# A change to a kernel

A Trainium2 kernel in raw Bass for eight cores. Each change is traced through the code before it is run; then its result is given, and at the end why.

## The inputs

From the reference program:

~~~python
kernel_name = 'mk_sandwich_d1_jaxref_4096_957ae6'
~~~

The reference program's inputs, by name, type and shape, before any split over the cores:

~~~text
L0_attn_u: float32 [4, 4096, 4096]
L0_attn_Lambda_ri: float32 [64, 2]
L0_attn_p_ri: float32 [64, 2]
L0_attn_q_ri: float32 [64, 2]
L0_attn_Vc_ri: float32 [64, 64, 2]
L0_attn_Ct_ri: float32 [1, 64, 2]
L0_attn_Bp: float32 [64, 1]
L0_attn_D: float32 [1]
L0_attn_log_step: float32 [1]
L0_ffn_gate_qweight: int32 [512, 11008]
L0_ffn_gate_scales: float32 [32, 11008]
L0_ffn_gate_qzeros: int32 [32, 1376]
L0_ffn_gate_g_idx: int32 [4096]
L0_ffn_up_qweight: int32 [512, 11008]
L0_ffn_up_scales: float32 [32, 11008]
L0_ffn_up_qzeros: int32 [32, 1376]
L0_ffn_up_g_idx: int32 [4096]
L0_ffn_down_qweight: int32 [1376, 4096]
L0_ffn_down_scales: float32 [86, 4096]
L0_ffn_down_qzeros: int32 [86, 512]
L0_ffn_down_g_idx: int32 [11008]
~~~

## The kernel

This version passes the check below. Parts that the changes do not touch are left out, as marked.

~~~python
import numpy as np
import ml_dtypes
import concourse.bass as bass
import concourse.mybir as mybir
from concourse.bass_utils import run_bass_kernel_spmd
F32 = mybir.dt.float32
BF16 = mybir.dt.bfloat16
U16 = mybir.dt.uint16
AF = mybir.ActivationFunctionType
ALU = mybir.AluOpType
P = 128
D = 4096
TOK = 2048
NT = TOK // P
INTER = 11008
NCH = INTER // P
EPS = 1e-5
NPL = 4
NG = 8
NBANK = 5
GB = [5, 6, 3, 4]
UB = [0, 1, 2, 7]
XSB = 7
NGRP = 22
RING = 4
NMG = 8
NKB = 11
TGW = 16384
UNITS = [(mg, kb) for mg in range(NMG) for kb in range(NKB)]
REM = [(0, 0), (2, 0), (0, 1), (2, 1), (1, 0), (1, 1)]
def inter_order():
    out = []
    for c in range(NCH):
        p = np.arange(P)
        if c < 80:
            kb, r = divmod(c, 8)
            s, h = divmod(r, 2)
            out.append(1024 * kb + 8 * p + 4 * h + s)
        else:
            third, nib = REM[c - 80]
            out.append(10240 + 2 * (128 * third + p) + nib)
    return np.concatenate(out)
def build_program():
    nc = bass.Bass("TRN2", target_bir_lowering=False)
    def dram_in(name, shape, dt):
        return nc.dram_tensor(name, list(shape), dt, kind="ExternalInput")
    x_h = dram_in("x", [TOK, D], F32)
# ... lines 48 to 50 left out
    tan_h = dram_in("tan", [2, 2048], F32)
    tab128_h = dram_in("tab128", [P, 544], F32)
    tab32_h = dram_in("tab32", [32, 608], F32)
    idb_h = dram_in("idb", [P, P], BF16)
    zero_h = dram_in("zero", [1, P], BF16)
    qw_h = {m: dram_in("qw" + m, [NCH, P, 1024], U16) for m in "gu"}
    sc_h = {m: dram_in("sc" + m, [NCH, D], F32) for m in "gu"}
# ... lines 58 to 64 left out
    out_h = nc.dram_tensor("out", [TOK, D], F32, kind="ExternalOutput")
    x1_h = nc.dram_tensor("x1_scr", [TOK, D], F32, kind="Internal")
    kpad_h = nc.dram_tensor("kpad_scr", [4224], BF16, kind="Internal")
    zc_h = {m: nc.dram_tensor("zc_" + m, [NCH, D], U16, kind="Internal") for m in "gu"}
    zcd_h = nc.dram_tensor("zc_d", [NCH, D], U16, kind="Internal")
    hs_h = nc.dram_tensor("h_scr", [4, P, NCH, 512], BF16, kind="Internal")
    wd_h = nc.dram_tensor("wd_scr", [NMG, P, NCH, 512], BF16, kind="Internal")
    base = (nc.sbuf_base + 31) // 32 * 32
    top = nc.sbuf_top
    def sba(name, shape, dt, at):
        nbytes = int(np.prod(shape[1:])) * mybir.dt.size(dt)
        assert at % 32 == 0 and base + at + nbytes <= top, (name, at, nbytes)
        return nc.alloc_sbuf_tensor_at(name, list(shape), dt, offset=base + at)
    def run(start, end):
        cur = [start]
        def place(name, shape, dt):
            at = (cur[0] + 31) // 32 * 32
            cur[0] = at + int(np.prod(shape[1:])) * mybir.dt.size(dt)
            assert cur[0] <= end, (name, cur[0], end)
            return sba(name, shape, dt, at)
        return place
    XT = 3936
    R0 = XT + 131072
    keep = run(0, XT)
    ident = keep("ident", [P, P], BF16)
    ssm = keep("ssm_s", [P, 12], F32)
    eps_t = keep("eps_t", [P, 1], F32)
    mv1, mv2, mv3, mv4 = (keep(f"mv{i}", [P, 2 * NT], F32) for i in (1, 2, 3, 4))
# ... lines 93 to 99 left out
    xt = sba("xt", [P, 65536], BF16, XT)
    xps = xt[:].ap[0][0]
    def xt_ap(col, dims):
        return bass.AP(xt[:].tensor, xt[:].offset + col, [[xps, P]] + dims)
    def ubf(c):
        return xt[:, 3 * TGW + c * 512 + 256:3 * TGW + c * 512 + 384]
    def uT(c):
        return xt[:, 3 * TGW + c * 512 + 384:3 * TGW + c * 512 + 512]
    pa = run(XT, XT + 32768)
    tan = pa("tan_s", [P, 2048], F32)
    dd = pa("dd", [P, 2048], F32)
# ... lines 111 to 143 left out
    toep = sba("toep", [P, D], BF16, R0)
    xb = [sba(f"xb{i}", [P, D], F32, R0 + 8192 + 16384 * i) for i in range(3)]
    yb = sba("yb", [P, D], F32, R0 + 57344)
    x1n = [sba(f"x1n{i}", [P, 1024], BF16, R0 + 73728 + 2048 * i) for i in range(2)]
# ... lines 148 to 168 left out
    xrow = [sba("xrow0", [P, D], F32, R0 + 40960), sba("xrow1", [P, D], F32, XT + 120832)]
    ring = [sba(f"ring{i}", [P, 2048], BF16, R0 + 57344 + 4096 * i) for i in range(RING)]
    pbank = [nc.psum_tensor(f"pb{i}", [P, 512], F32).__enter__() for i in range(8)]
    def pbf(i):
        return pbank[i][:].bitcast(BF16)
    def colap(t, off, dims, rows=P):
        a = t[:]
        return bass.AP(a.tensor, a.offset + off, [[a.ap[0][0], rows]] + dims)
    def twice(t, n):
        return colap(t, 0, [[0, 2], [1, n]])
    sems = {}
    for nm in ["d_par", "d_tn0", "d_tn1", "d_tn2", "d_tn3", "d_tab", "d_id", "d_z", "d_zst", "d_kp", "d_t0", "d_t1", "d_t2", "d_t3",
               "d_x00", "d_x01", "d_x10", "d_x11", "d_x20", "d_x21",
               "d_x1s0", "d_x1s1",
               "d_g0", "d_g1", "d_u0", "d_u1", "d_wl", "d_wst", "d_hst",
               "d_hl0", "d_hl1", "d_hl2", "d_hl3",
               "d_r0", "d_r1", "d_r2", "d_r3", "d_xw0", "d_xw1",
               "d_o0", "d_o1", "d_o2", "d_o3",
               "p_a", "p_u", "p_conv", "p_xs", "p_g", "p_up", "p_d",
               "v_seq", "v_a", "v_dd", "v_vec", "v_rec", "v_z", "v_s1", "v_y", "v_s2", "v_x1", "v_s3",
               "v_wg", "v_wu", "v_wd", "v_h", "v_s4", "v_f",
               "a_seq", "a_a", "a_s1", "a_un", "a_uT", "a_r2", "a_nbx", "a_x1n", "a_xt",
               "a_silu", "a_ev", "a_f"]:
        sems[nm] = nc.alloc_semaphore(name=nm)
    for q in range(NGRP):
        sems[f"d_h{q}"] = nc.alloc_semaphore(name=f"d_h{q}")
    S = type("S", (), sems)
    d_x = [[S.d_x00, S.d_x01], [S.d_x10, S.d_x11], [S.d_x20, S.d_x21]]
    d_tn = [S.d_tn0, S.d_tn1, S.d_tn2, S.d_tn3]
    d_t = [S.d_t0, S.d_t1, S.d_t2, S.d_t3]
    d_x1s = [S.d_x1s0, S.d_x1s1]
    d_w = {"g": [S.d_g0, S.d_g1], "u": [S.d_u0, S.d_u1]}
    d_hl = [S.d_hl0, S.d_hl1, S.d_hl2, S.d_hl3]
    d_r = [S.d_r0, S.d_r1, S.d_r2, S.d_r3]
# ... lines 203 to 208 left out
    def W(eng, tag, sem, val):
        if val <= 0 or seen.get((tag, sem.name), 0) >= val:
            return
        seen[(tag, sem.name)] = val
        eng.wait_ge(sem, val)
    def n_g(t, g):
        return NG * t + NG - g
    def tg_outer(m, i):
        return (m == "g" and i == 0) or (m == "u" and i == NCH - 1)
    def n_plane(m, i, s):
        if s == NPL - 1:
            return 7 * i + 7
        return 7 * i + (4 + s if tg_outer(m, i) else 1 + s)
    def n_bank(m, i, tg):
        if tg_outer(m, i) and tg < 3:
            return 7 * i + tg + 1
        return 7 * i + 4 + tg
    def n_wgrp(M, q):
        return 25 * M + (25 if q == NGRP - 1 else q + 1)
    def n_obank(M, tt):
        return 25 * M + 22 + tt
    def extra(i):
        return 1 <= i <= 6
    def units_by(i):
        return min(len(UNITS), i + 1 + min(i, 6))
    blk = nc.Block().__enter__()
    @blk.sync
    def _(sy):
        sy.dma_start(out=ssm[:], in_=sp_h.ap()).then_inc(S.d_par, 16)
        sy.dma_start(out=vct[:], in_=vct_h.ap()).then_inc(S.d_par, 16)
        sy.dma_start(out=bp[:], in_=bp_h.ap()).then_inc(S.d_par, 16)
        for p in range(4):
            sy.dma_start(out=tan[0:64, 512 * p:512 * p + 512],
                         in_=bass.AP(tan_h, 512 * p, [[0, 64], [1, 512]])
                         ).then_inc(d_tn[p], 16)
        sy.dma_start(out=tab128[:], in_=tab128_h.ap()).then_inc(S.d_tab, 16)
        sy.dma_start(out=tab32[:], in_=tab32_h.ap()).then_inc(S.d_tab, 16)
        sy.dma_start(out=ident[:], in_=idb_h.ap()).then_inc(S.d_id, 16)
        sy.dma_start(out=bass.AP(kpad_h, 0, [[P, 1], [1, P]]),
                     in_=zero_h.ap()).then_inc(S.d_kp, 16)
        def load_x(t):
            for h in range(2):
                sy.dma_start(out=xb[t % 3][:, 2048 * h:2048 * h + 2048],
                             in_=bass.AP(x_h, t * P * D + 2048 * h, [[D, P], [1, 2048]])
                             ).then_inc(d_x[t % 3][h], 16)
        load_x(0)
        for m in "gu":
            sy.dma_start(out=zs[m][:], in_=zq_h[m].ap()).then_inc(S.d_z, 16)
        sy.dma_start(out=zsd[:], in_=zqd_h.ap()).then_inc(S.d_z, 16)
        load_x(1)
        sy.wait_ge(S.v_a, 5)
        sy.dma_start(out=bass.AP(kpad_h, P, [[P, 32], [1, P]]),
                     in_=ktb[:]).then_inc(S.d_kp, 16)
        sy.wait_ge(S.d_kp, 32)
        for k in range(4):
            sy.dma_start(out=toep[:, 1024 * k:1024 * k + 1024],
                         in_=bass.AP(kpad_h, 1 + 1024 * k, [[1, P], [1, 1024]])
                         ).then_inc(d_t[k], 16)
        load_x(2)
        def store_x1(t, h):
            sy.wait_ge(S.v_x1, 4 * t + 2 * h + 2)
            sy.dma_start(out=bass.AP(x1_h, t * P * D + 2048 * h, [[D, P], [1, 2048]]),
                         in_=xb[t % 3][:, 2048 * h:2048 * h + 2048]
                         ).then_inc(d_x1s[h], 16)
        def load_w(m, i):
            W(sy, "sy", v_w[m], NPL * (i - 1))
            ds = d_w[m][i % 2]
            sy.dma_start(out=qw[m][i % 2][:],
                         in_=bass.AP(qw_h[m], i * P * 1024, [[1024, P], [1, 1024]])
                         ).then_inc(ds, 16)
            sy.dma_start(out=sc[m][i % 2][:],
                         in_=bass.AP(sc_h[m], i * D, [[512, 8], [0, 16], [1, 512]])
                         ).then_inc(ds, 16)
            sy.dma_start(out=zz[m][i % 2][:],
                         in_=bass.AP(zc_h[m], i * D, [[512, 8], [0, 16], [1, 512]])
                         ).then_inc(ds, 16)
        sy.wait_ge(S.v_z, 3)
        for m in "gu":
            sy.dma_start(out=bass.AP(zc_h[m], 0, [[32, P], [D, NCH], [1, 32]]),
                         in_=zu[m][:]).then_inc(S.d_zst, 16)
        sy.dma_start(out=bass.AP(zcd_h, 0, [[2752, P], [1, 2752]]),
                     in_=zud[:]).then_inc(S.d_zst, 16)
        for m_ in range(NT):
            store_x1(m_, 0)
            store_x1(m_, 1)
            if m_ + 3 < NT:
                for h in range(2):
                    sy.wait_ge(d_x1s[h], 16 * (m_ + 1))
                sy.wait_ge(S.a_x1n, 4 * m_ + 4)
                load_x(m_ + 3)
            if m_ == NT - 3:
                sy.wait_ge(S.d_zst, 48)
                for h in range(2):
                    sy.wait_ge(d_x1s[h], 16 * (m_ + 1))
                sy.wait_ge(S.a_x1n, 4 * m_ + 4)
                load_w("g", 0)
            if m_ == NT - 2:
                for h in range(2):
                    sy.wait_ge(d_x1s[h], 16 * (m_ + 1))
                sy.wait_ge(S.a_x1n, 4 * m_ + 4)
                load_w("u", 0)
        for h in range(2):
            sy.wait_ge(d_x1s[h], 16 * NT)
        sy.wait_ge(S.a_x1n, 4 * NT)
        def load_unit(u):
            mg, kb = UNITS[u]
            sy.dma_start(out=qd[:], in_=bass.AP(qd_h, (mg * NKB + kb) * P * 1024,
                                                [[1024, P], [1, 1024]])
                         ).then_inc(S.d_wl, 16)
            if kb < 10:
                at = 8 * kb * D + 512 * mg
                sy.dma_start(out=sd[:, 0:512],
                             in_=bass.AP(sd_h, at, [[D, 8], [0, 16], [1, 512]])
                             ).then_inc(S.d_wl, 16)
                sy.dma_start(out=zd[:, 0:512],
                             in_=bass.AP(zcd_h, at, [[D, 8], [0, 16], [1, 512]])
                             ).then_inc(S.d_wl, 16)
                return
            for k, third in enumerate((0, 2, 1)):
                at = (80 + 2 * third) * D + 512 * mg
                sy.dma_start(out=sd[:, 512 * k:512 * k + 512],
                             in_=bass.AP(sd_h, at, [[D, 2], [0, 64], [1, 512]])
                             ).then_inc(S.d_wl, 16)
                sy.dma_start(out=zd[:, 512 * k:512 * k + 512],
                             in_=bass.AP(zcd_h, at, [[D, 2], [0, 64], [1, 512]])
                             ).then_inc(S.d_wl, 16)
        def store_unit(u):
            mg, kb = UNITS[u]
            n = 8 if kb < 10 else 6
            sy.wait_ge(S.v_wd, NPL * (u + 1))
            sy.dma_start(out=bass.AP(wd_h, mg * P * NCH * 512 + 8 * kb * 512,
                                     [[NCH * 512, P], [1, 512 * n]]),
                         in_=wdo[:, 0:512 * n]).then_inc(S.d_wst, 16)
        def store_h(i):
            sy.wait_ge(S.v_h, 4 * i + 4)
            sy.dma_start(out=bass.AP(hs_h, 512 * i, [[NCH * 512, P], [P * NCH * 512, 4], [1, 512]]),
                         in_=hT[:].rearrange("p (a b) -> p a b", a=4)).then_inc(S.d_hst, 16)
        def load_ring(n):
            M, q = divmod(n, NGRP)
            if n >= RING:
                W(sy, "sy", S.p_d, n_wgrp((n - RING) // NGRP, (n - RING) % NGRP))
            wide = min(4, NCH - 4 * q) * 512
            sy.dma_start(out=ring[n % RING][:, 0:wide],
                         in_=bass.AP(wd_h, (M % NMG) * P * NCH * 512 + q * 2048,
                                     [[NCH * 512, P], [1, wide]])
                         ).then_inc(d_r[n % RING], 16)
        def load_h(b, q):
            wide = min(4, NCH - 4 * q) * 512
            sy.dma_start(out=hb[:, q * 2048:q * 2048 + wide],
                         in_=bass.AP(hs_h, b * P * NCH * 512 + q * 2048,
                                     [[NCH * 512, P], [1, wide]])
                         ).then_inc(d_h[q], 16)
# ... lines 361 to 388 left out
        for tg in range(1, 4):
# ... lines 390 to 394 left out
                load_h(b + 1, k - 7 * NGRP)
    @blk.gpsimd
    def _(g):
        for h in range(2):
            g.wait_ge(d_x1s[h], 16 * NT)
        g.wait_ge(S.p_up, 7 * NCH)
        g.wait_ge(S.v_h, 4 * NCH)
        g.wait_ge(S.d_wst, 16 * len(UNITS))
        def load_xrow(j):
            g.dma_start(out=xrow[j % 2][:], in_=bass.AP(x1_h, j * P * D, [[D, P], [1, D]])
                        ).then_inc(d_xw[j % 2], 16)
        load_xrow(0)
        load_xrow(1)
        for j in range(NT):
            for h in range(2):
                g.wait_ge(S.v_f, 2 * j + h + 1)
                g.dma_start(out=bass.AP(out_h, j * P * D + 2048 * h, [[D, P], [1, 2048]]),
                            in_=orow[j % 4][:, 2048 * h:2048 * h + 2048]
                            ).then_inc(d_o[j % 4], 16)
            if j + 2 < NT:
                load_xrow(j + 2)
        for tt in range(4):
            g.wait_ge(d_o[tt], 128)
    @blk.scalar
    def _(sc_):
# ... lines 420 to 425 left out
        sc_.activation(out=step[:], in_=ssm[:, 10:11], func=AF.Exp).then_inc(S.a_a, 1)
# ... lines 427 to 430 left out
        def norm_u(t):
            nonlocal seq
            sc_.wait_ge(S.v_s1, t + 1)
            sc_.activation(out=r1[:, t:t + 1], in_=mv1[:, 2 * t + 1:2 * t + 2], func=AF.Ln,
                           bias=eps_t[:, 0:1]).then_inc(S.a_seq, 1)
            seq += 1
            sc_.wait_ge(S.a_seq, seq)
            sc_.activation(out=r1[:, t:t + 1], in_=r1[:, t:t + 1], func=AF.Exp,
                           scale=-0.5).then_inc(S.a_seq, 1)
            seq += 1
            sc_.wait_ge(S.a_seq, seq)
            sc_.mul(b1[:, t:t + 1], nm1[:, t:t + 1], r1[:, t:t + 1]).then_inc(S.a_seq, 1)
            seq += 1
            sc_.mul(s1[:, t:t + 1], ssm[:, 11:12], r1[:, t:t + 1]).then_inc(S.a_s1, 1)
            sc_.wait_ge(S.a_seq, seq)
            W(sc_, "a", S.p_u, NG * t)
            for h in (1, 0):
                sc_.activation(out=xt_ap(3 * TGW + 383 + 8192 * h, [[512, 16], [-1, 128]]),
                               in_=xb[t % 3][:, 2048 * h:2048 * h + 2048].rearrange(
                                   "p (a b) -> p a b", a=16),
                               func=AF.Identity, scale=r1[:, t:t + 1],
                               bias=b1[:, t:t + 1]).then_inc(S.a_un, 1)
        def copy_u(t, g):
            W(sc_, "a", S.p_u, n_g(t, g))
            if t > 0:
                W(sc_, "a", S.p_conv, n_g(t - 1, g))
            sc_.activation(out=xt_ap(3 * TGW + 4 * g * 512 + 384, [[512, 4], [1, 128]]),
                           in_=pbf(5 + g % 2)[:, 0:512].rearrange("p (a b) -> p a b", a=4),
                           func=AF.Identity).then_inc(S.a_uT, 1)
        def copy_x(t, s):
            sc_.wait_ge(S.p_xs, 4 * t + s + 1)
            W(sc_, "a", S.d_zst, 48)
            if t == NT - 2:
                W(sc_, "a", S.p_u, NG * NT)
            if t == NT - 1:
                W(sc_, "a", S.p_conv, NG * NT)
            sc_.activation(out=xt_ap((t // 4) * TGW + s * 512 + (t % 4) * 128,
                                     [[2048, 8], [1, 128]]),
                           in_=pbf(XSB).rearrange("p (a b) -> p a b", a=8),
                           func=AF.Identity).then_inc(S.a_xt, 1)
        def scale_y(t):
            nonlocal seq
            sc_.wait_ge(S.v_s2, t + 1)
            sc_.activation(out=r2[:, t:t + 1], in_=mv2[:, 2 * t + 1:2 * t + 2], func=AF.Ln,
                           bias=eps_t[:, 0:1]).then_inc(S.a_seq, 1)
            seq += 1
            sc_.wait_ge(S.a_seq, seq)
            sc_.activation(out=r2[:, t:t + 1], in_=r2[:, t:t + 1], func=AF.Exp,
                           scale=-0.5).then_inc(S.a_r2, 1)
            sc_.wait_ge(S.a_r2, t + 1)
            sc_.mul(nbx[:, t:t + 1], nm2[:, t:t + 1], r2[:, t:t + 1]).then_inc(S.a_nbx, 1)
        def norm_x1(t):
            nonlocal seq
            sc_.wait_ge(S.v_s3, t + 1)
            sc_.activation(out=r3[:, t:t + 1], in_=mv3[:, 2 * t + 1:2 * t + 2], func=AF.Ln,
                           bias=eps_t[:, 0:1]).then_inc(S.a_seq, 1)
            seq += 1
            sc_.wait_ge(S.a_seq, seq)
            sc_.activation(out=r3[:, t:t + 1], in_=r3[:, t:t + 1], func=AF.Exp,
                           scale=-0.5).then_inc(S.a_seq, 1)
            seq += 1
            sc_.wait_ge(S.a_seq, seq)
            sc_.mul(b3[:, t:t + 1], nm3[:, t:t + 1], r3[:, t:t + 1]).then_inc(S.a_seq, 1)
            seq += 1
            sc_.wait_ge(S.a_seq, seq)
        def part_x1(t, q):
            W(sc_, "a", S.p_xs, 4 * t + q - 1)
            sc_.activation(out=x1n[q % 2][:], in_=xb[t % 3][:, 1024 * q:1024 * q + 1024],
                           func=AF.Identity, scale=r3[:, t:t + 1],
                           bias=b3[:, t:t + 1]).then_inc(S.a_x1n, 1)
        norm_u(0)
        for g in range(NG - 1, -1, -1):
            copy_u(0, g)
        for t in range(NT + 1):
            if t >= 1:
                scale_y(t - 1)
            if t + 1 < NT:
                norm_u(t + 1)
            more = t + 1 < NT
            if more:
                copy_u(t + 1, 7)
                copy_u(t + 1, 6)
            if t >= 1:
                norm_x1(t - 1)
                part_x1(t - 1, 0)
                part_x1(t - 1, 1)
            if more:
                copy_u(t + 1, 5)
                copy_u(t + 1, 4)
            if t >= 1:
                copy_x(t - 1, 0)
                part_x1(t - 1, 2)
            if more:
                copy_u(t + 1, 3)
            if t >= 1:
                copy_x(t - 1, 1)
                part_x1(t - 1, 3)
            if more:
                copy_u(t + 1, 2)
            if t >= 1:
                copy_x(t - 1, 2)
            if more:
                copy_u(t + 1, 1)
            if t >= 1:
                copy_x(t - 1, 3)
            if more:
                copy_u(t + 1, 0)
        for i in range(NCH):
            for tg in range(4):
                sc_.wait_ge(S.p_g, n_bank("g", i, tg))
                W(sc_, "a", S.v_h, 4 * (i - 1) + tg + 1)
                sc_.activation(out=silu[tg][:], in_=pbank[GB[tg]][:],
                               func=AF.Silu).then_inc(S.a_silu, 1)
        for b in range(4):
            for mg in range(NMG):
                M = b * NMG + mg
                banks = GB if M % 2 == 0 else UB
                for tt in range(4):
                    sc_.wait_ge(S.p_d, n_obank(M, tt))
                    if M == 0:
                        W(sc_, "a", S.p_up, 7 * NCH)
# ... lines 552 to 579 left out
    def _(v):
        seq = 0
        def self_tick(inst):
            nonlocal seq
            inst.then_inc(S.v_seq, 1)
            seq += 1
# ... lines 586 to 609 left out
        def p22(i):
            return colap(pr4[i], 0, [[2, 2], [1, 2]])
# ... lines 612 to 630 left out
        def stats_x(t):
            for h in range(2):
                v.wait_ge(d_x[t % 3][h], 16 * (t // 3 + 1))
                for k in range(4 * h, 4 * h + 4):
                    self_tick(v.bn_stats(out=st1[t % 2][:, 6 * k:6 * k + 6],
                                         in_=xb[t % 3][:, 512 * k:512 * k + 512]))
            v.wait_ge(S.v_seq, seq)
            self_tick(v.bn_aggr(out=mv1[:, 2 * t:2 * t + 2], in_=st1[t % 2][:]))
            v.wait_ge(S.v_seq, seq)
            v.tensor_scalar(out=nm1[:, t:t + 1], in0=mv1[:, 2 * t:2 * t + 1], scalar1=-1.0,
                            scalar2=None, op0=ALU.mult).then_inc(S.v_s1, 1)
# ... lines 642 to 654 left out
        def kc(k):
            return colap(kk, k, [[8, 32]])
# ... lines 657 to 726 left out
        def stats_y(t):
            v.wait_ge(S.v_seq, seq)
            self_tick(v.bn_aggr(out=mv2[:, 2 * t:2 * t + 2], in_=st2[t % 2][:]))
            v.wait_ge(S.v_seq, seq)
            v.tensor_scalar(out=nm2[:, t:t + 1], in0=mv2[:, 2 * t:2 * t + 1], scalar1=-1.0,
                            scalar2=None, op0=ALU.mult).then_inc(S.v_s2, 1)
# ... lines 733 to 749 left out
        def take_y(t):
            v.wait_ge(S.a_s1, t + 1)
            for g in range(NG - 1, -1, -1):
                n = n_g(t, g)
                cut = yb[:, 512 * g:512 * g + 512]
                v.wait_ge(S.p_conv, n)
                v.scalar_tensor_tensor(out=cut, in0=xb[t % 3][:, 512 * g:512 * g + 512],
                                       scalar=s1[:, t:t + 1],
                                       in1=pbank[(n - 1) % NBANK][:],
                                       op0=ALU.mult, op1=ALU.add).then_inc(S.v_y, 1)
                v.wait_ge(S.v_y, n)
                self_tick(v.bn_stats(out=st2[t % 2][:, 6 * g:6 * g + 6], in_=cut))
        def pair(t, at=0):
            return t[:, at:at + 1024].rearrange("p (a b) -> p a b", a=2)
        def unpack(out, src, s):
            self_tick(v.tensor_scalar(out=out, in0=src, scalar1=4 * s, scalar2=15,
                                      op0=ALU.logical_shift_right, op1=ALU.bitwise_and))
# ... lines 767 to 825 left out
        def make_h(i):
            if i > 0:
                v.wait_ge(S.d_hst, 16 * i)
            for tg in range(4):
                v.wait_ge(S.a_silu, 4 * i + tg + 1)
                v.wait_ge(S.p_up, n_bank("u", i, tg))
                v.tensor_tensor(out=hT[:, 512 * tg:512 * tg + 512], in0=silu[tg][:],
                                in1=pbank[UB[tg]][:], op=ALU.mult).then_inc(S.v_h, 1)
# ... lines 834 to 857 left out
        for b in range(4):
            for mg in range(NMG):
                M = b * NMG + mg
# ... lines 861 to 881 left out
    def _(te):
# ... lines 883 to 887 left out
        for p in range(4):
            te.wait_ge(S.v_rec, p + 1)
            for l0 in range(4 * p, 4 * p + 4):
                o = pbank[0][:, 16 * l0:16 * l0 + 16]
                te.matmul(o, rr[:, P * l0:P * l0 + P], vr2[:], start=True, stop=False)
                inst = te.matmul(o, dr[:, P * l0:P * l0 + P], vd2[:], start=False, stop=True)
        inst.then_inc(S.p_a, 1)
        te.wait_ge(S.d_tab, 32)
        te.wait_ge(S.v_a, 3)
        te.matmul(pbank[2][0:32, 0:256], aa[0][:], tab128[:, 32:288], start=True, stop=False)
        te.matmul(pbank[2][0:32, 0:256], aa[1][:], tab128[:, 288:544], start=False,
                  stop=True).then_inc(S.p_a, 1)
        te.wait_ge(S.v_a, 4)
        for k, gk in enumerate((0, 1, 2, 2)):
            inst = te.matmul(pbank[3][0:32, 0:P], tab32[:, 32 * gk:32 * gk + 32],
                             m12[:, P * k:P * k + P], start=(k == 0), stop=(k == 3))
        inst.then_inc(S.p_a, 1)
        te.wait_ge(S.d_id, 16)
        def turn_u(t, g):
            W(te, "p", S.a_un, 2 * t + (1 if g >= 4 else 2))
            W(te, "p", S.a_uT, n_g(t, g) - 2)
            for k in range(4):
                inst = te.transpose(pbf(5 + g % 2)[:, P * k:P * k + P], ubf(4 * g + k), ident[:])
            inst.then_inc(S.p_u, 1)
        def turn_x(t, s):
            W(te, "p", S.a_x1n, 4 * t + s + 1)
            W(te, "p", S.a_xt, 4 * t + s)
            for k in range(8):
                at = 4 * (k % 2) + k // 2
                inst = te.transpose(pbf(XSB)[:, P * k:P * k + P],
                                    x1n[s % 2][:, at:at + 1017:8], ident[:])
            inst.then_inc(S.p_xs, 1)
        def conv(t, g):
            n = n_g(t, g)
            bank = pbank[(n - 1) % NBANK]
            W(te, "p", S.v_y, n - NBANK)
            for c in range(4 * g - 1, -1, -1):
                W(te, "p", S.a_uT, n_g(t, c // 4))
                for k in range((4 * g - c + 3) // 8 + 1):
                    W(te, "p", d_t[k], 16)
                te.matmul(bank[:], uT(c), toep[:, P * (4 * g - c):P * (4 * g - c) + 512],
                          start=(c == 4 * g - 1), stop=False)
            for k in range(4):
                W(te, "p", S.a_uT, n_g(t, g))
                inst = te.matmul(bank[:, P * k:512], uT(4 * g + k), toep[:, 0:512 - P * k],
                                 start=(g == 0 and k == 0), stop=(k == 3))
            inst.then_inc(S.p_conv, 1)
        for g in range(NG - 1, -1, -1):
            turn_u(0, g)
        for t in range(NT):
            more = t + 1 < NT
            conv(t, 7)
            conv(t, 6)
            if more:
                turn_u(t + 1, 7)
            conv(t, 5)
            if more:
                turn_u(t + 1, 6)
            conv(t, 4)
            if more:
                turn_u(t + 1, 5)
            for g in (3, 2, 1, 0):
                conv(t, g)
                if more and g > 0:
                    turn_u(t + 1, g + 1)
                if t >= 1 and g > 0:
                    turn_x(t - 1, 3 - g)
            if more:
                turn_u(t + 1, 1)
            if t >= 1:
                turn_x(t - 1, 3)
            if more:
                turn_u(t + 1, 0)
        def mm(m, i, s, c, tg):
            bank = pbank[(GB if m == "g" else UB)[tg]]
            return te.matmul(bank[:], wt[m][:, P * c:P * c + P],
                             xt[:, TGW * tg + 512 * c:TGW * tg + 512 * c + 512],
                             start=(c == 0), stop=(c == 31))
        def product(m, i):
            free, gone = (S.a_silu, 4 * (i - 1)) if m == "g" else (S.v_h, 4 * (i - 1))
            for c in range(32):
                W(te, "p", v_w[m], NPL * i + c // 8 + 1)
                for tg in range(4):
                    if c == 0 and i > 0:
                        W(te, "p", free, gone + tg + 1)
                    inst = mm(m, i, c // 8, c, tg)
                    if c == 31 or (c % 8 == 7 and tg == 3):
                        inst.then_inc(p_c[m], 1)
        def product_by_bank(m, i, tg):
            if i > 0:
                W(te, "p", S.a_silu if m == "g" else S.v_h, 4 * (i - 1) + tg + 1)
            for c in range(32):
                W(te, "p", v_w[m], NPL * i + c // 8 + 1)
                inst = mm(m, i, c // 8, c, tg)
                if c == 31 or (c % 8 == 7 and tg == 3):
                    inst.then_inc(p_c[m], 1)
        te.wait_ge(S.v_y, NG * NT)
        for tg in range(3):
            te.wait_ge(S.a_xt, 16 * tg + 16)
            product_by_bank("g", 0, tg)
        for s in range(4):
            turn_x(NT - 1, s)
        te.wait_ge(S.a_xt, 64)
        product_by_bank("g", 0, 3)
        product("u", 0)
        for i in range(1, NCH):
            product("g", i)
            if i < NCH - 1:
                product("u", i)
        for tg in range(4):
            product_by_bank("u", NCH - 1, tg)
        n = 0
        for b in range(4):
            for mg in range(NMG):
                M = b * NMG + mg
# ... lines 1003 to 1046 left out
    at = 2 * np.pi * (l0[:, None] * j1[None, :]) / 4096
# ... lines 1048 to 1050 left out
_NC_CACHE = {}
def layout_gate(qweight, scales, qzeros, order):
    q = np.ascontiguousarray(qweight[:, order]).view(np.uint16)
    q = q.reshape(4, P, NCH, P, 2).transpose(2, 1, 4, 0, 3)
    s = scales[:, order].reshape(4, 8, NCH, P).transpose(2, 1, 0, 3)
    main = np.ascontiguousarray(qzeros[:, 0:1280]).view(np.uint16)
    main = main.reshape(4, 8, 10, 4, 32, 2).transpose(1, 0, 3, 2, 5, 4).reshape(P, 20, 32)
    tail = np.ascontiguousarray(qzeros[:, 1280:1376]).view(np.uint8)
    tail = tail.reshape(4, 8, 3, 4, 32).transpose(1, 0, 3, 2, 4).reshape(P, 3, 32)
    tail = tail[:, [0, 2, 1], :].astype(np.uint16)
    z = np.concatenate([main, tail], axis=1)
    return (np.ascontiguousarray(q).reshape(NCH, P, 1024),
            np.ascontiguousarray(s).reshape(NCH, D), np.ascontiguousarray(z).reshape(P, 736))
def layout_down(qweight, qzeros):
    main = np.ascontiguousarray(qweight[0:1280]).view(np.uint16)
    main = main.reshape(10, P, NMG, 512, 2).transpose(2, 0, 1, 4, 3)
    tail = np.ascontiguousarray(qweight[1280:1376]).view(np.uint8).reshape(96, D, 4)
    tail = np.ascontiguousarray(tail.transpose(0, 2, 1)).reshape(3, P, NMG, 512)
    low = np.ascontiguousarray(np.stack([tail[0], tail[1]], axis=-1)).view(np.uint16)[..., 0]
    high = tail[2].astype(np.uint16)
    tail = np.stack([low, high], axis=2).transpose(1, 0, 2, 3)[:, None]
    q = np.concatenate([main, tail], axis=1)
    z = np.ascontiguousarray(qzeros).view(np.uint16)
    return np.ascontiguousarray(q).reshape(NMG, NKB, P, 1024), z.reshape(P, 688)
def kernel(**inputs):
# ... lines 1076 to 1081 left out
    def arr(name, dt, shape):
        return np.ascontiguousarray(np.asarray(inputs[name]).reshape(shape), dt)
# ... lines 1084 to 1096 left out
    order = inter_order()
    base = {"ssm": ssm, "vct": vct, "bp": arr("L0_attn_Bp", np.float32, (64, 1)),
            "tan": tan, "tab128": tab128, "tab32": tab32,
            "idb": np.eye(P).astype(ml_dtypes.bfloat16),
            "zero": np.zeros((1, P), ml_dtypes.bfloat16)}
    for m, name in (("g", "gate"), ("u", "up")):
        q, s, z = layout_gate(arr(f"L0_ffn_{name}_qweight", np.int32, (512, INTER)),
# ... lines 1104 to 1114 left out
    return np.concatenate(outs, axis=0).reshape(4, 4096, 4096)
~~~

## The check

Each version is built for the chip and then run in the instruction-level simulator with its race detector on. The run must end, and the outputs must be finite and agree with the reference within bounds. A version can fail by a data race, a semaphore race, a deadlock, NaN or inf, wrong values, a read of memory that it has not written, or a refusal by the build. The simulator fills memory that was never written with NaN and refuses most reads of bytes that still belong to an earlier tile.

## Change 1, to the kernel above

~~~diff
--- before.py
+++ after.py
@@ -17,10 +17,11 @@
 EPS = 1e-5
 NPL = 4
 NG = 8
-NBANK = 5
+NBANK = 8
 GB = [5, 6, 3, 4]
 UB = [0, 1, 2, 7]
-XSB = 7
+PIECE = [(24, 32), (16, 24), (8, 16), (4, 8), (0, 4)]
+PIECE_OF = [next(p for p, (lo, hi) in enumerate(PIECE) if lo <= c < hi) for c in range(32)]
 NGRP = 22
 RING = 4
 NMG = 8
@@ -51,7 +52,6 @@
     tan_h = dram_in("tan", [2, 2048], F32)
     tab128_h = dram_in("tab128", [P, 544], F32)
     tab32_h = dram_in("tab32", [32, 608], F32)
-    idb_h = dram_in("idb", [P, P], BF16)
     zero_h = dram_in("zero", [1, P], BF16)
     qw_h = {m: dram_in("qw" + m, [NCH, P, 1024], U16) for m in "gu"}
     sc_h = {m: dram_in("sc" + m, [NCH, D], F32) for m in "gu"}
@@ -86,7 +86,6 @@
     XT = 3936
     R0 = XT + 131072
     keep = run(0, XT)
-    ident = keep("ident", [P, P], BF16)
     ssm = keep("ssm_s", [P, 12], F32)
     eps_t = keep("eps_t", [P, 1], F32)
     mv1, mv2, mv3, mv4 = (keep(f"mv{i}", [P, 2 * NT], F32) for i in (1, 2, 3, 4))
@@ -101,10 +100,13 @@
     xps = xt[:].ap[0][0]
     def xt_ap(col, dims):
         return bass.AP(xt[:].tensor, xt[:].offset + col, [[xps, P]] + dims)
-    def ubf(c):
-        return xt[:, 3 * TGW + c * 512 + 256:3 * TGW + c * 512 + 384]
+    UB0, UT0 = 3 * TGW + 2 * D, 3 * TGW + 3 * D
     def uT(c):
-        return xt[:, 3 * TGW + c * 512 + 384:3 * TGW + c * 512 + 512]
+        return xt[:, UT0 + P * c:UT0 + P * c + P]
+    def x1T(tg, c):
+        if tg < 3:
+            return xt[:, TGW * tg + 512 * c:TGW * tg + 512 * c + 512]
+        return xt_ap(3 * TGW + P * c, [[D, 4], [1, P]])
     pa = run(XT, XT + 32768)
     tan = pa("tan_s", [P, 2048], F32)
     dd = pa("dd", [P, 2048], F32)
@@ -169,25 +171,24 @@
     xrow = [sba("xrow0", [P, D], F32, R0 + 40960), sba("xrow1", [P, D], F32, XT + 120832)]
     ring = [sba(f"ring{i}", [P, 2048], BF16, R0 + 57344 + 4096 * i) for i in range(RING)]
     pbank = [nc.psum_tensor(f"pb{i}", [P, 512], F32).__enter__() for i in range(8)]
-    def pbf(i):
-        return pbank[i][:].bitcast(BF16)
     def colap(t, off, dims, rows=P):
         a = t[:]
         return bass.AP(a.tensor, a.offset + off, [[a.ap[0][0], rows]] + dims)
     def twice(t, n):
         return colap(t, 0, [[0, 2], [1, n]])
     sems = {}
-    for nm in ["d_par", "d_tn0", "d_tn1", "d_tn2", "d_tn3", "d_tab", "d_id", "d_z", "d_zst", "d_kp", "d_t0", "d_t1", "d_t2", "d_t3",
+    for nm in ["d_par", "d_tn0", "d_tn1", "d_tn2", "d_tn3", "d_tab", "d_z", "d_zst", "d_kp", "d_t0", "d_t1", "d_t2", "d_t3",
                "d_x00", "d_x01", "d_x10", "d_x11", "d_x20", "d_x21",
-               "d_x1s0", "d_x1s1",
+               "d_s00", "d_s01", "d_s10", "d_s11", "d_s20", "d_s21",
                "d_g0", "d_g1", "d_u0", "d_u1", "d_wl", "d_wst", "d_hst",
                "d_hl0", "d_hl1", "d_hl2", "d_hl3",
                "d_r0", "d_r1", "d_r2", "d_r3", "d_xw0", "d_xw1",
                "d_o0", "d_o1", "d_o2", "d_o3",
-               "p_a", "p_u", "p_conv", "p_xs", "p_g", "p_up", "p_d",
+               "d_ut0", "d_ut1", "d_ut2", "d_ut3", "d_ut4", "d_xt0", "d_xt1", "d_xt2", "d_xt3",
+               "p_a", "p_conv", "p_g", "p_up", "p_d",
                "v_seq", "v_a", "v_dd", "v_vec", "v_rec", "v_z", "v_s1", "v_y", "v_s2", "v_x1", "v_s3",
                "v_wg", "v_wu", "v_wd", "v_h", "v_s4", "v_f",
-               "a_seq", "a_a", "a_s1", "a_un", "a_uT", "a_r2", "a_nbx", "a_x1n", "a_xt",
+               "a_seq", "a_a", "a_s1", "a_un", "a_r2", "a_nbx", "a_x1n",
                "a_silu", "a_ev", "a_f"]:
         sems[nm] = nc.alloc_semaphore(name=nm)
     for q in range(NGRP):
@@ -196,7 +197,9 @@
     d_x = [[S.d_x00, S.d_x01], [S.d_x10, S.d_x11], [S.d_x20, S.d_x21]]
     d_tn = [S.d_tn0, S.d_tn1, S.d_tn2, S.d_tn3]
     d_t = [S.d_t0, S.d_t1, S.d_t2, S.d_t3]
-    d_x1s = [S.d_x1s0, S.d_x1s1]
+    d_ut = [S.d_ut0, S.d_ut1, S.d_ut2, S.d_ut3, S.d_ut4]
+    d_xt = [S.d_xt0, S.d_xt1, S.d_xt2, S.d_xt3]
+    d_x1s = [[S.d_s00, S.d_s01], [S.d_s10, S.d_s11], [S.d_s20, S.d_s21]]
     d_w = {"g": [S.d_g0, S.d_g1], "u": [S.d_u0, S.d_u1]}
     d_hl = [S.d_hl0, S.d_hl1, S.d_hl2, S.d_hl3]
     d_r = [S.d_r0, S.d_r1, S.d_r2, S.d_r3]
@@ -243,19 +246,20 @@
                          ).then_inc(d_tn[p], 16)
         sy.dma_start(out=tab128[:], in_=tab128_h.ap()).then_inc(S.d_tab, 16)
         sy.dma_start(out=tab32[:], in_=tab32_h.ap()).then_inc(S.d_tab, 16)
-        sy.dma_start(out=ident[:], in_=idb_h.ap()).then_inc(S.d_id, 16)
         sy.dma_start(out=bass.AP(kpad_h, 0, [[P, 1], [1, P]]),
                      in_=zero_h.ap()).then_inc(S.d_kp, 16)
-        def load_x(t):
-            for h in range(2):
-                sy.dma_start(out=xb[t % 3][:, 2048 * h:2048 * h + 2048],
-                             in_=bass.AP(x_h, t * P * D + 2048 * h, [[D, P], [1, 2048]])
-                             ).then_inc(d_x[t % 3][h], 16)
-        load_x(0)
         for m in "gu":
             sy.dma_start(out=zs[m][:], in_=zq_h[m].ap()).then_inc(S.d_z, 16)
         sy.dma_start(out=zsd[:], in_=zqd_h.ap()).then_inc(S.d_z, 16)
-        load_x(1)
+        def turn_u(t, p):
+            lo, hi = PIECE[p]
+            W(sy, "sy", S.a_un, 2 * t + (1 if lo >= 16 else 2))
+            W(sy, "sy", S.p_conv, n_g(t - 1, lo // 4))
+            sy.dma_start(out=xt_ap(UT0 + P * lo, [[P, hi - lo], [1, P]]),
+                         in_=xt[:, UB0 + P * lo:UB0 + P * hi],
+                         transpose=True).then_inc(d_ut[p], 16)
+        for p in range(5):
+            turn_u(0, p)
         sy.wait_ge(S.v_a, 5)
         sy.dma_start(out=bass.AP(kpad_h, P, [[P, 32], [1, P]]),
                      in_=ktb[:]).then_inc(S.d_kp, 16)
@@ -264,12 +268,21 @@
             sy.dma_start(out=toep[:, 1024 * k:1024 * k + 1024],
                          in_=bass.AP(kpad_h, 1 + 1024 * k, [[1, P], [1, 1024]])
                          ).then_inc(d_t[k], 16)
-        load_x(2)
-        def store_x1(t, h):
-            sy.wait_ge(S.v_x1, 4 * t + 2 * h + 2)
-            sy.dma_start(out=bass.AP(x1_h, t * P * D + 2048 * h, [[D, P], [1, 2048]]),
-                         in_=xb[t % 3][:, 2048 * h:2048 * h + 2048]
-                         ).then_inc(d_x1s[h], 16)
+        def turn_x(t, q):
+            sy.wait_ge(S.a_x1n, 4 * t + q + 1)
+            W(sy, "sy", S.d_zst, 48)
+            if t == NT - 2:
+                for p in range(5):
+                    W(sy, "sy", d_ut[p], 16 * NT)
+            if t == NT - 1:
+                W(sy, "sy", S.p_conv, NG * NT)
+            if t < 12:
+                to = xt_ap((t // 4) * TGW + q * 512 + (t % 4) * P, [[2048, 8], [1, P]])
+            else:
+                to = xt_ap(3 * TGW + (t % 4) * D + q * P, [[512, 8], [1, P]])
+            sy.dma_start(out=to,
+                         in_=x1n[q % 2][:].rearrange("p (a b) -> p a b", a=8),
+                         transpose=True).then_inc(d_xt[q], 16)
         def load_w(m, i):
             W(sy, "sy", v_w[m], NPL * (i - 1))
             ds = d_w[m][i % 2]
@@ -288,27 +301,31 @@
                          in_=zu[m][:]).then_inc(S.d_zst, 16)
         sy.dma_start(out=bass.AP(zcd_h, 0, [[2752, P], [1, 2752]]),
                      in_=zud[:]).then_inc(S.d_zst, 16)
-        for m_ in range(NT):
-            store_x1(m_, 0)
-            store_x1(m_, 1)
-            if m_ + 3 < NT:
+        for t in range(NT):
+            if t == NT - 1:
                 for h in range(2):
-                    sy.wait_ge(d_x1s[h], 16 * (m_ + 1))
-                sy.wait_ge(S.a_x1n, 4 * m_ + 4)
-                load_x(m_ + 3)
-            if m_ == NT - 3:
-                sy.wait_ge(S.d_zst, 48)
-                for h in range(2):
-                    sy.wait_ge(d_x1s[h], 16 * (m_ + 1))
-                sy.wait_ge(S.a_x1n, 4 * m_ + 4)
+                    sy.wait_ge(d_x1s[1][h], 16 * 5)
                 load_w("g", 0)
-            if m_ == NT - 2:
-                for h in range(2):
-                    sy.wait_ge(d_x1s[h], 16 * (m_ + 1))
-                sy.wait_ge(S.a_x1n, 4 * m_ + 4)
-                load_w("u", 0)
+            if t >= 1:
+                turn_x(t - 1, 0)
+                turn_x(t - 1, 1)
+            if t + 1 < NT:
+                turn_u(t + 1, 0)
+                turn_u(t + 1, 1)
+            if t >= 1:
+                turn_x(t - 1, 2)
+                turn_x(t - 1, 3)
+            if t + 1 < NT:
+                turn_u(t + 1, 2)
+                turn_u(t + 1, 3)
+                turn_u(t + 1, 4)
+        for q in range(4):
+            turn_x(NT - 1, q)
         for h in range(2):
-            sy.wait_ge(d_x1s[h], 16 * NT)
+            sy.wait_ge(d_x1s[2][h], 16 * 5)
+        load_w("u", 0)
+        for h in range(2):
+            sy.wait_ge(d_x1s[0][h], 16 * 6)
         sy.wait_ge(S.a_x1n, 4 * NT)
         def load_unit(u):
             mg, kb = UNITS[u]
@@ -395,8 +412,33 @@
                 load_h(b + 1, k - 7 * NGRP)
     @blk.gpsimd
     def _(g):
+        def load_x(t):
+            for h in range(2):
+                g.dma_start(out=xb[t % 3][:, 2048 * h:2048 * h + 2048],
+                            in_=bass.AP(x_h, t * P * D + 2048 * h, [[D, P], [1, 2048]])
+                            ).then_inc(d_x[t % 3][h], 16)
+        def store_x1(t, h):
+            g.wait_ge(S.v_x1, 4 * t + 2 * h + 2)
+            g.dma_start(out=bass.AP(x1_h, t * P * D + 2048 * h, [[D, P], [1, 2048]]),
+                        in_=xb[t % 3][:, 2048 * h:2048 * h + 2048]
+                        ).then_inc(d_x1s[t % 3][h], 16)
+        g.wait_ge(d_tn[3], 32)
+        load_x(0)
+        load_x(1)
+        for t in range(NT):
+            if t == 0:
+                g.wait_ge(d_t[3], 16)
+                load_x(2)
+            store_x1(t, 0)
+            store_x1(t, 1)
+            if t + 3 < NT:
+                for h in range(2):
+                    g.wait_ge(d_x1s[t % 3][h], 16 * (t // 3 + 1))
+                g.wait_ge(S.a_x1n, 4 * t + 4)
+                load_x(t + 3)
         for h in range(2):
-            g.wait_ge(d_x1s[h], 16 * NT)
+            for k in range(3):
+                g.wait_ge(d_x1s[k][h], 16 * (6 if k == 0 else 5))
         g.wait_ge(S.p_up, 7 * NCH)
         g.wait_ge(S.v_h, 4 * NCH)
         g.wait_ge(S.d_wst, 16 * len(UNITS))
@@ -443,31 +485,14 @@
             seq += 1
             sc_.mul(s1[:, t:t + 1], ssm[:, 11:12], r1[:, t:t + 1]).then_inc(S.a_s1, 1)
             sc_.wait_ge(S.a_seq, seq)
-            W(sc_, "a", S.p_u, NG * t)
+            for p in range(5):
+                W(sc_, "a", d_ut[p], 16 * t)
             for h in (1, 0):
-                sc_.activation(out=xt_ap(3 * TGW + 383 + 8192 * h, [[512, 16], [-1, 128]]),
+                sc_.activation(out=xt_ap(UB0 + P - 1 + 2048 * h, [[P, 16], [-1, P]]),
                                in_=xb[t % 3][:, 2048 * h:2048 * h + 2048].rearrange(
                                    "p (a b) -> p a b", a=16),
                                func=AF.Identity, scale=r1[:, t:t + 1],
                                bias=b1[:, t:t + 1]).then_inc(S.a_un, 1)
-        def copy_u(t, g):
-            W(sc_, "a", S.p_u, n_g(t, g))
-            if t > 0:
-                W(sc_, "a", S.p_conv, n_g(t - 1, g))
-            sc_.activation(out=xt_ap(3 * TGW + 4 * g * 512 + 384, [[512, 4], [1, 128]]),
-                           in_=pbf(5 + g % 2)[:, 0:512].rearrange("p (a b) -> p a b", a=4),
-                           func=AF.Identity).then_inc(S.a_uT, 1)
-        def copy_x(t, s):
-            sc_.wait_ge(S.p_xs, 4 * t + s + 1)
-            W(sc_, "a", S.d_zst, 48)
-            if t == NT - 2:
-                W(sc_, "a", S.p_u, NG * NT)
-            if t == NT - 1:
-                W(sc_, "a", S.p_conv, NG * NT)
-            sc_.activation(out=xt_ap((t // 4) * TGW + s * 512 + (t % 4) * 128,
-                                     [[2048, 8], [1, 128]]),
-                           in_=pbf(XSB).rearrange("p (a b) -> p a b", a=8),
-                           func=AF.Identity).then_inc(S.a_xt, 1)
         def scale_y(t):
             nonlocal seq
             sc_.wait_ge(S.v_s2, t + 1)
@@ -494,47 +519,25 @@
             seq += 1
             sc_.wait_ge(S.a_seq, seq)
         def part_x1(t, q):
-            W(sc_, "a", S.p_xs, 4 * t + q - 1)
-            sc_.activation(out=x1n[q % 2][:], in_=xb[t % 3][:, 1024 * q:1024 * q + 1024],
+            if q < 2:
+                W(sc_, "a", d_xt[q + 2], 16 * t)
+            else:
+                W(sc_, "a", d_xt[q - 2], 16 * (t + 1))
+            sc_.activation(out=colap(x1n[q % 2], 0, [[1, P], [P, 2], [2 * P, 4]]),
+                           in_=xb[t % 3][:, 1024 * q:1024 * q + 1024].rearrange(
+                               "p (a k s) -> p a k s", k=2, s=4),
                            func=AF.Identity, scale=r3[:, t:t + 1],
                            bias=b3[:, t:t + 1]).then_inc(S.a_x1n, 1)
         norm_u(0)
-        for g in range(NG - 1, -1, -1):
-            copy_u(0, g)
         for t in range(NT + 1):
             if t >= 1:
                 scale_y(t - 1)
             if t + 1 < NT:
                 norm_u(t + 1)
-            more = t + 1 < NT
-            if more:
-                copy_u(t + 1, 7)
-                copy_u(t + 1, 6)
             if t >= 1:
                 norm_x1(t - 1)
-                part_x1(t - 1, 0)
-                part_x1(t - 1, 1)
-            if more:
-                copy_u(t + 1, 5)
-                copy_u(t + 1, 4)
-            if t >= 1:
-                copy_x(t - 1, 0)
-                part_x1(t - 1, 2)
-            if more:
-                copy_u(t + 1, 3)
-            if t >= 1:
-                copy_x(t - 1, 1)
-                part_x1(t - 1, 3)
-            if more:
-                copy_u(t + 1, 2)
-            if t >= 1:
-                copy_x(t - 1, 2)
-            if more:
-                copy_u(t + 1, 1)
-            if t >= 1:
-                copy_x(t - 1, 3)
-            if more:
-                copy_u(t + 1, 0)
+                for q in range(4):
+                    part_x1(t - 1, q)
         for i in range(NCH):
             for tg in range(4):
                 sc_.wait_ge(S.p_g, n_bank("g", i, tg))
@@ -902,66 +905,34 @@
             inst = te.matmul(pbank[3][0:32, 0:P], tab32[:, 32 * gk:32 * gk + 32],
                              m12[:, P * k:P * k + P], start=(k == 0), stop=(k == 3))
         inst.then_inc(S.p_a, 1)
-        te.wait_ge(S.d_id, 16)
-        def turn_u(t, g):
-            W(te, "p", S.a_un, 2 * t + (1 if g >= 4 else 2))
-            W(te, "p", S.a_uT, n_g(t, g) - 2)
-            for k in range(4):
-                inst = te.transpose(pbf(5 + g % 2)[:, P * k:P * k + P], ubf(4 * g + k), ident[:])
-            inst.then_inc(S.p_u, 1)
-        def turn_x(t, s):
-            W(te, "p", S.a_x1n, 4 * t + s + 1)
-            W(te, "p", S.a_xt, 4 * t + s)
-            for k in range(8):
-                at = 4 * (k % 2) + k // 2
-                inst = te.transpose(pbf(XSB)[:, P * k:P * k + P],
-                                    x1n[s % 2][:, at:at + 1017:8], ident[:])
-            inst.then_inc(S.p_xs, 1)
         def conv(t, g):
             n = n_g(t, g)
             bank = pbank[(n - 1) % NBANK]
             W(te, "p", S.v_y, n - NBANK)
-            for c in range(4 * g - 1, -1, -1):
-                W(te, "p", S.a_uT, n_g(t, c // 4))
+            full = [c for c in range(4 * g - 1, -1, -1) if c >= 4 or g == 1]
+            last = [c for c in range(3, -1, -1) if g > 1]
+            def whole(c, start=False, stop=False):
+                W(te, "p", d_ut[PIECE_OF[c]], 16 * (t + 1))
                 for k in range((4 * g - c + 3) // 8 + 1):
                     W(te, "p", d_t[k], 16)
-                te.matmul(bank[:], uT(c), toep[:, P * (4 * g - c):P * (4 * g - c) + 512],
-                          start=(c == 4 * g - 1), stop=False)
+                return te.matmul(bank[:], uT(c), toep[:, P * (4 * g - c):P * (4 * g - c) + 512],
+                                 start=start, stop=stop)
+            for c in full:
+                whole(c, start=(c == 4 * g - 1))
             for k in range(4):
-                W(te, "p", S.a_uT, n_g(t, g))
+                W(te, "p", d_ut[PIECE_OF[4 * g + k]], 16 * (t + 1))
                 inst = te.matmul(bank[:, P * k:512], uT(4 * g + k), toep[:, 0:512 - P * k],
-                                 start=(g == 0 and k == 0), stop=(k == 3))
+                                 start=(g == 0 and k == 0), stop=(k == 3 and not last))
+            for c in last:
+                inst = whole(c, stop=(c == 0))
             inst.then_inc(S.p_conv, 1)
-        for g in range(NG - 1, -1, -1):
-            turn_u(0, g)
         for t in range(NT):
-            more = t + 1 < NT
-            conv(t, 7)
-            conv(t, 6)
-            if more:
-                turn_u(t + 1, 7)
-            conv(t, 5)
-            if more:
-                turn_u(t + 1, 6)
-            conv(t, 4)
-            if more:
-                turn_u(t + 1, 5)
-            for g in (3, 2, 1, 0):
+            for g in range(NG - 1, -1, -1):
                 conv(t, g)
-                if more and g > 0:
-                    turn_u(t + 1, g + 1)
-                if t >= 1 and g > 0:
-                    turn_x(t - 1, 3 - g)
-            if more:
-                turn_u(t + 1, 1)
-            if t >= 1:
-                turn_x(t - 1, 3)
-            if more:
-                turn_u(t + 1, 0)
         def mm(m, i, s, c, tg):
             bank = pbank[(GB if m == "g" else UB)[tg]]
             return te.matmul(bank[:], wt[m][:, P * c:P * c + P],
-                             xt[:, TGW * tg + 512 * c:TGW * tg + 512 * c + 512],
+                             x1T(tg, c),
                              start=(c == 0), stop=(c == 31))
         def product(m, i):
             free, gone = (S.a_silu, 4 * (i - 1)) if m == "g" else (S.v_h, 4 * (i - 1))
@@ -982,13 +953,10 @@
                 if c == 31 or (c % 8 == 7 and tg == 3):
                     inst.then_inc(p_c[m], 1)
         te.wait_ge(S.v_y, NG * NT)
-        for tg in range(3):
-            te.wait_ge(S.a_xt, 16 * tg + 16)
+        for tg in range(4):
+            for q in range(4):
+                te.wait_ge(d_xt[q], 64 * tg + 64)
             product_by_bank("g", 0, tg)
-        for s in range(4):
-            turn_x(NT - 1, s)
-        te.wait_ge(S.a_xt, 64)
-        product_by_bank("g", 0, 3)
         product("u", 0)
         for i in range(1, NCH):
             product("g", i)
@@ -1097,7 +1065,6 @@
     order = inter_order()
     base = {"ssm": ssm, "vct": vct, "bp": arr("L0_attn_Bp", np.float32, (64, 1)),
             "tan": tan, "tab128": tab128, "tab32": tab32,
-            "idb": np.eye(P).astype(ml_dtypes.bfloat16),
             "zero": np.zeros((1, P), ml_dtypes.bfloat16)}
     for m, name in (("g", "gate"), ("u", "up")):
         q, s, z = layout_gate(arr(f"L0_ffn_{name}_qweight", np.int32, (512, INTER)),
~~~

### Trace

1. Hunks in order.
- Constants: NBANK 5→8; XSB goes; PIECE cuts 32 chunks into five.
- Inputs and SBUF: `idb`, `ident` go; UB0 = 57344 and UT0 = 61440 columns of xt; `x1T` gives tg 3 its own layout.
- `pbf` goes. Semaphores: d_id, d_x1s0, d_x1s1, p_u, p_xs, a_uT, a_xt go; five d_ut, four d_xt and six d_x1s enter.
- Sync: x loads and x1 stores leave; `turn_u` and `turn_x` become transposing DMAs; load_w moves.
- GpSimd takes x loads and x1 stores.
- Scalar: copy_u and copy_x go; x1n is written permuted.
- Tensor: transposes go, conv is reordered, the tg waits change.
- Host: `idb` goes.

2. PIECE. Chunks 24–31 give piece 0, 16–23 piece 1, 8–15 piece 2, 4–7 piece 3, 0–3 piece 4. All 32 are covered, and UB0 is distinct from the list UB.

3. Is u laid out the same? `xt_ap(UB0 + P - 1 + 2048 * h, [[P, 16], [-1, P]])` writes each chunk reversed, as before. Chunk c sits at UB0+128c; the DMA takes UB0+128lo to UB0+128hi and writes `[P, hi - lo, P]` at UT0+128lo; `uT(c)` reads UT0+128c. Addresses agree.

4. Are the transposing DMAs legal? The skill's DMA page wants a 2-byte dtype, SP or ACT, an SBUF destination, 32-byte alignment and partitions in multiples of 16. The data is BF16 on SP; XT = 3936 = 123·32, R0 = 135008 = 4219·32, and column steps are 256 bytes. The two calls differ in form: turn_u gives a 2-D source [128, 1024], turn_x a 3-D source [128, 8, 128], both to 3-D destinations. Read as blockwise [p, a, b] to [b, a, p], both sizes agree. The Trainium skill does not say how the builder pairs these dims, so this stays the least supported access. All transposes issue from SP, so the two-stream corruption does not arise; load_x on GpSimd is plain.

5. UB reuse. norm_u(t) does `W(sc_, "a", d_ut[p], 16 * t)` for all five pieces. For t=1 this asks 16 each, all of turn_u(0). turn_u(1) itself needs a_un 3 or 4, so no later increment can meet the wait. h=1 is written first, hence +1 for lo ≥ 16 and +2 below. Matches.

6. UT reuse. turn_u(t,p) waits p_conv n_g(t-1, lo//4). For t=1: piece 0, g=6, n=2; piece 1, g=4, n=4; piece 2, g=2, n=6; piece 3, g=1, n=7; piece 4, g=0, n=8. conv(g) reads chunks up to 4g+3, so conv(5) reaches 23, conv(3) 15, conv(1) 7, conv(0) 3. Each piece is dead once its counted conv completes. At t=0 the values are ≤ 0 and W skips. Each d_ut has one DMA in flight, because that conv waited on the previous count.

7. conv. g=7: full is 27..4 with start at 27, then four diagonals, then 3..0 with stop at 0. g=2: full 7..4, last 3..0. g=1: full 3..0, stop at k=3. g=0: the diagonal with k=0 starts over 512 columns. Only the first matmul of a group clears the bank's bits. The widest toep read is 3584+512 = 4096 and waits all four d_t.

8. Banks. With NBANK 8, conv n uses (n-1)%8 and waits v_y n-8; take_y reads the same formula. Could conv(0) collide with table results in banks 0, 2, 3? conv waits d_t[0], issued after `S.v_a, 5`, which follows the last table product. Banks 5, 6 and 7 have lost their transposes. The gate products start after `te.wait_ge(S.v_y, NG * NT)`, so all eight have been drained by then.

9. x1n permutation. Source column 8a+4k+s goes to a+128k+256s, so block j = k+2s holds columns 8p+4k+s. The old transpose j took `at = 4*(j%2)+j//2`, the same. Destination for t<12: chunk q+4j at 512·chunk + 128(t%4). For tg 3: q·128+512j = 128·chunk inside a tile of D columns, and `x1T` reads `[[D, 4], [1, P]]` at 128c. Equal, 512 columns.

10. x1n slots. part_x1(t,0) waits d_xt[2] 16t; part_x1(t,2) waits d_xt[0] 16(t+1). Those are the prior readers of slot 0; slot 1 mirrors this. A second d_xt[0] increment for t+1 needs part_x1(t+1,0), which follows part_x1(t,2)'s wait. One in flight per semaphore.

11. tg 3 overwrites. Tile 14 lands on UB, and turn_x(14) waits each d_ut at 256. Tile 15 lands on UT, and turn_x(15) waits p_conv 128. Tiles 12 and 13 take columns 49152–57343, which u no longer uses. The Tensor queue waits d_xt[q] at 64, 128, 192, 256 before each tg. No gap.

12. Could sync and scalar lock? Scalar trip t: scale_y(t-1), norm_u(t+1), parts of t-1. Sync trip t: turn_x(t-1, 0 and 1), turn_u(t+1, 0 and 1), turn_x(t-1, 2 and 3), remaining turn_u. Parts 2 and 3 wait only on turn_x 0 and 1, which precede turn_u. turn_u(t+1,1) needs conv(t,4), n=8t+4, so v_y 8t-4, inside take_y(t-1). norm_u(t+2) needs turn_u(t+1,4), hence conv(t,0) and v_y 8t, which take_y(t-1) supplies. No cycle in the printed lines.

13. Startup. turn_u(0) now precedes the v_a 5 wait; it needs norm_u(0), hence x(0), loaded after `g.wait_ge(d_tn[3], 32)`. Sync shows only 16 on d_tn[3] (partitions 0–63); partitions 64–127 must be loaded elsewhere, in left-out scalar lines. load_x(2) waits d_t[3], which follows d_kp 32, keeping the old bound. The v_z 3 wait now precedes turn_u(1); the order of unpack_z on Vector is left out.

14. xb and x1 stores. Slot counts are 6, 5, 5 for t=0..15. load_x(t+3) waits `16 * (t // 3 + 1)` and a_x1n 4t+4. At t=12 that is 80 on slot 0, right. Each store half has its own semaphore and slot.

15. load_w. "g" at trip 15 waits slot 1 at 80 (t=13), and turn_x(13,3) already waited a_x1n 56 on sync. "u" follows turn_x(15) and slot 2 at 80. Neither is earlier than its old bound. Being later matters only if Vector needs "u" 0 before finishing x1 of tile 15; deq and make_x1 call order is left out, and nothing printed shows it.

16. Removed names: no printed use of pbf, XSB, ident, p_u, p_xs, a_uT or a_xt remains. Semaphores grow by eight, to roughly 110.

17. Weighing: every slot, bank and count in the printed lines closes. What could still fail is the transposing DMA's 3-D pairing in turn_x (a refusal or wrong values), then a startup hang through unseen lines. The riskiest new write is tiles 14 and 15 over UB and UT, closed by `W(sy, "sy", d_ut[p], 16 * NT)` and `W(sy, "sy", S.p_conv, NG * NT)`. The forecast is a pass.

Verdict before the run: it passes the check (chance of passing: 71 in 100).

### Result

The version passed the check. It also gave the right result on a Trainium2 chip.

## Why change 1 passed

A near version failed with a semaphore race:

~~~text
SemaphoreRace: Pool (I-3483) increments semaphore 119:d_x1s0 from 224 to 240 and is not ordered after SP (I-487)'s wait for it >= 224, which can be met by Pool (I-3479) (incremented it to 224) and also by this update: on hardware the wait may pass after either.
~~~

From that version to this one:

~~~diff
--- before.py
+++ after.py
@@ -180,5 +180,5 @@
     for nm in ["d_par", "d_tn0", "d_tn1", "d_tn2", "d_tn3", "d_tab", "d_z", "d_zst", "d_kp", "d_t0", "d_t1", "d_t2", "d_t3",
                "d_x00", "d_x01", "d_x10", "d_x11", "d_x20", "d_x21",
-               "d_x1s0", "d_x1s1",
+               "d_s00", "d_s01", "d_s10", "d_s11", "d_s20", "d_s21",
                "d_g0", "d_g1", "d_u0", "d_u1", "d_wl", "d_wst", "d_hst",
                "d_hl0", "d_hl1", "d_hl2", "d_hl3",
@@ -200,5 +200,5 @@
     d_ut = [S.d_ut0, S.d_ut1, S.d_ut2, S.d_ut3, S.d_ut4]
     d_xt = [S.d_xt0, S.d_xt1, S.d_xt2, S.d_xt3]
-    d_x1s = [S.d_x1s0, S.d_x1s1]
+    d_x1s = [[S.d_s00, S.d_s01], [S.d_s10, S.d_s11], [S.d_s20, S.d_s21]]
     d_w = {"g": [S.d_g0, S.d_g1], "u": [S.d_u0, S.d_u1]}
     d_hl = [S.d_hl0, S.d_hl1, S.d_hl2, S.d_hl3]
@@ -305,5 +305,5 @@
             if t == NT - 1:
                 for h in range(2):
-                    sy.wait_ge(d_x1s[h], 16 * (NT - 2))
+                    sy.wait_ge(d_x1s[1][h], 16 * 5)
                 load_w("g", 0)
             if t >= 1:
@@ -323,8 +323,8 @@
             turn_x(NT - 1, q)
         for h in range(2):
-            sy.wait_ge(d_x1s[h], 16 * (NT - 1))
+            sy.wait_ge(d_x1s[2][h], 16 * 5)
         load_w("u", 0)
         for h in range(2):
-            sy.wait_ge(d_x1s[h], 16 * NT)
+            sy.wait_ge(d_x1s[0][h], 16 * 6)
         sy.wait_ge(S.a_x1n, 4 * NT)
         def load_unit(u):
@@ -422,5 +422,5 @@
             g.dma_start(out=bass.AP(x1_h, t * P * D + 2048 * h, [[D, P], [1, 2048]]),
                         in_=xb[t % 3][:, 2048 * h:2048 * h + 2048]
-                        ).then_inc(d_x1s[h], 16)
+                        ).then_inc(d_x1s[t % 3][h], 16)
         g.wait_ge(d_tn[3], 32)
         load_x(0)
@@ -434,9 +434,10 @@
             if t + 3 < NT:
                 for h in range(2):
-                    g.wait_ge(d_x1s[h], 16 * (t + 1))
+                    g.wait_ge(d_x1s[t % 3][h], 16 * (t // 3 + 1))
                 g.wait_ge(S.a_x1n, 4 * t + 4)
                 load_x(t + 3)
         for h in range(2):
-            g.wait_ge(d_x1s[h], 16 * NT)
+            for k in range(3):
+                g.wait_ge(d_x1s[k][h], 16 * (6 if k == 0 else 5))
         g.wait_ge(S.p_up, 7 * NCH)
         g.wait_ge(S.v_h, 4 * NCH)
~~~

The riskiest place is the x1 store completion once stores moved to Pool. The passing line is `).then_inc(d_x1s[t % 3][h], 16)`.

The near version used one `d_x1s[h]` for all tiles. In its tile loop Pool waits for a store only while `t + 3 < NT`, so nothing on Pool holds tile 14's store behind the completion of tile 13's or behind SP's wait. SP's wait at `16 * (NT - 2)` = 224 expects tile 13. The message names I-3479 (to 224) and I-3483 (224 to 240); `d_x1s0` gains 16 per tile from half 0 alone, so these are the tile 13 and tile 14 stores of half 0. Rule, from the message: a wait must not be meetable by an unordered later increment. The DMA skill page adds why: engines finish separately, so two DMAs in flight can fill one count together.

In the starting kernel SP itself issued the stores and waited at `m_ == NT - 3` and `m_ == NT - 2` before the next one.

Per slot, tile 13 is the fifth and last store on slot 1 (80), tile 14 the fifth on slot 2 (80), tile 15 the sixth on slot 0 (96). Earlier waits, such as 80 at tile 12, precede Pool's next store on that slot.

The trace in hindsight. Step 14 came nearest to the deciding place: "Slot counts are 6, 5, 5", 80 at tile 12, one semaphore per half and slot. It did not ask whether a later store could meet SP's waits, which is what the near version shows; step 17 put the 3-D pairing first among what could fail and called the UB and UT writes the riskiest new write instead. One detail is wrong without bearing on the result: step 4's 2-D source `[128, 1024]` holds for pieces 0 to 2 only, since pieces 3 and 4 give [128, 512]. The result settles step 4's doubt on the 3-D pairing of the transposing DMAs, and the doubts in steps 13 and 15, which rested on left-out lines (the other half of `d_tn[3]`, unpack_z order, deq and make_x1 order).

To carry over. When DMA stores move to another queue, check for every wait on their semaphore whether the next store on it is issued only after that wait or after the completion of the stores that the wait counts; otherwise give each buffer slot its own semaphore and recount the totals.
